# A change to a kernel

A Trainium2 kernel in raw Bass. Each change is traced through the code before it is run; then its result is given, and at the end why.

## The inputs

From the reference program:

~~~python
kernel_name = 'mk_adaln_ffn_d1_seqx_r8_5de5d0'
~~~

The reference program's inputs, by name, type and shape:

~~~text
x: float32 [32, 32, 256]
cond_2048: float32 [32, 256]
L0_cond_ada_w: float32 [256, 1536]
L0_cond_ada_b: float32 [1536]
L0_cond_qkv_w: float32 [256, 6144]
L0_cond_qkv_b: float32 [6144]
L0_cond_out_w: float32 [2048, 256]
L0_cond_out_b: float32 [256]
L0_cond_ffn_w1: float32 [256, 1024]
L0_cond_ffn_b1: float32 [1024]
L0_cond_ffn_w2: float32 [1024, 256]
L0_cond_ffn_b2: float32 [256]
L0_ffn_w1: float32 [1024, 256]
L0_ffn_g1: float32 [256]
L0_ffn_w2: float32 [1024, 256]
L0_ffn_g2: float32 [256]
L0_ffn_w3: float32 [256, 1024]
L0_ffn_g3: float32 [1024]
~~~

## The kernel

This version passes the check below. Parts that the changes do not touch are left out, as marked.

~~~python
from contextlib import ExitStack
import concourse.bass as bass
from concourse import mybir
F32 = mybir.dt.float32
F32R = mybir.dt.float32r
BF16 = mybir.dt.bfloat16
ALU = mybir.AluOpType
ACT = mybir.ActivationFunctionType
AX = mybir.AxisListType
P = 128
LN_EPS = 1e-6
RMS_EPS = 1e-8
QUANT_FLOOR = 1e-4
ROUND = 1.5 * 2.0 ** 23
ATANH_HALF = 0.5493061443340549
TERN_ORDER = (2, 0, 1)
FFN_STEPS = 34
class Count:
    def __init__(self, sem, start=0):
        self.sem, self.start, self.n = sem, start, 0
    def up(self, instruction):
        instruction.then_inc(self.sem, 1)
        self.n += 1
        return self.start + self.n
def adaln_bitffn(nc, x, cond, ada_w, ada_b, qkv_w, qkv_b, out_w, out_b, ffn_w1, ffn_b1, ffn_w2, ffn_b2,
                 w1, g1, w2, g2, w3, g3, out):
    NB, TB, D = x.shape
    T = NB * TB
    NT = T // P
    KD = D // P
    INNER = out_w.shape[0]
    DH = P
    H = INNER // DH
    HG = 4
    NG = H // HG
    GC = HG * DH
    MLP = ffn_w1.shape[1]
    MT = MLP // P
    BPT = P // TB
    SM_SCALE = float(DH) ** -0.5
    QT = 2 * P
    NQ = T // QT
    QB = QT // TB
    NPROJ = HG + 2
    HALVES = 2
    HW = GC // HALVES
    MC = MLP // 2
    x_d = x.rearrange("b t d -> (b t) d").rearrange("(n p) d -> p n d", p=P)
    out_d = out.rearrange("b t d -> (b t) d").rearrange("(n p) d -> p n d", p=P)
    adaw_d = ada_w.rearrange("(k p) c -> p k c", p=P)
    qkvw_d = qkv_w.rearrange("(k p) c -> p k c", p=P)
    wo_d = out_w.rearrange("(h p) c -> p h c", p=P)
    ffn1_d = ffn_w1.rearrange("(k p) c -> p k c", p=P)
    ffn2_d = ffn_w2.rearrange("(m p) c -> p m c", p=P)
    tern_d = [w1.rearrange("(n p) d -> p n d", p=P), w2.rearrange("(n p) d -> p n d", p=P),
              w3.rearrange("(n p) h -> p n h", p=P)]
    gate_rows_d = nc.dram_tensor("gate_rows_scratch", (NB, 2 * D), F32, kind="Internal").ap()
    gate_tiles_d = gate_rows_d.rearrange("(t j) c -> j t c", j=BPT)
    def row(ap1d, n=P):
        return ap1d.rearrange("(a c) -> a c", a=1).broadcast_to([n, ap1d.shape[0]])
    with ExitStack() as ctx:
        def sb(name, shape, dt=F32):
            return ctx.enter_context(nc.sbuf_tensor(name, shape, dt))
        def sem(name):
            return ctx.enter_context(nc.semaphore(name))
        ident = sb("ident", [P, P])
        ident_bf = sb("ident_bf", [P, P], BF16)
        ones = sb("ones", [P, P])
        minus_half = sb("minus_half", [P, 2])
        NBIAS = 6 * KD + 3 * H + MT
        bias_cols = sb("bias_cols", [P, NBIAS])
        QKVB, B1 = 6 * KD, 6 * KD + 3 * H
        cond_t = sb("cond_t", [P, KD, NB])
        ada_t = sb("ada_t", [P, 4 * KD, NB])
        xin = sb("xin", [P, NT, D])
        x1 = sb("x1", [P, KD, T])
        x1_hi = sb("x1_hi", [P, KD, QT], F32R)
        x1_lo = sb("x1_lo", [P, KD, QT], F32R)
        CH = 2 * KD * HW
        VW = KD * GC
        SLOT = HALVES * CH
        w_stage = sb("w_stage", [P, SLOT + VW])
        w_hi = sb("w_hi", [P, SLOT + VW], F32R)
        w_lo = sb("w_lo", [P, SLOT + VW], F32R)
        wo_stage = sb("wo_stage", [P, HG, D])
        wo_hi = sb("wo_hi", [P, HG, D], F32R)
        wo_lo = sb("wo_lo", [P, HG, D], F32R)
        f1_hi = sb("f1_hi", [P, KD, MLP], F32R)
        f1_lo = sb("f1_lo", [P, KD, MLP], F32R)
        f2_hi = sb("f2_hi", [P, MT, D], F32R)
        f2_lo = sb("f2_lo", [P, MT, D], F32R)
        q_t = sb("q_t", [P, HG, QT])
        k_t = sb("k_t", [P, HG, QT])
        v_sb = sb("v_sb", [P, 2, GC])
        scores = sb("scores", [P, 2, HG, TB])
        row_max = sb("row_max", [P, 2, HG])
        row_sum = sb("row_sum", [P, 2, HG])
        row_rec = sb("row_rec", [P, 2, HG])
        probs_t = sb("probs_t", [P, 2, HG, P])
        at_hi = sb("at_hi", [P, 2, HG, P], F32R)
        at_lo = sb("at_lo", [P, 2, HG, P], F32R)
        xa = sb("xa", [P, 2, D])
        gate1 = sb("gate1", [P, 2, D])
        gate2 = sb("gate2", [P, 2, D])
        out_b_row = sb("out_b_row", [P, D])
        bv_row = sb("bv_row", [P, INNER])
        b2_row = sb("b2_row", [P, D])
        g12_row = sb("g12_row", [P, 2, D])
        g3_row = sb("g3_row", [P, MLP])
        w12t = sb("w12t", [P, 2, KD, MLP], BF16)
        w3t = sb("w3t", [P, MT, D], BF16)
        bn = sb("bn", [P, NT, 6])
        mv = sb("mv", [P, NT, 2])
        var_eps = sb("var_eps", [P, NT])
        rstd = sb("rstd", [P, NT])
        abs_sum = sb("abs_sum", [P, 3])
        abs_mean = sb("abs_mean", [P, 3])
        thr = sb("thr", [P, 3, 2])
        ratio = sb("ratio", [P, 3, 2])
        alpha = sb("alpha", [P, 3])
        x2_hi = sb("x2_hi", [P, KD, QT], F32R)
        x2_lo = sb("x2_lo", [P, KD, QT], F32R)
        h_hi = sb("h_hi", [P, MT, QT], F32R)
        h_lo = sb("h_lo", [P, MT, QT], F32R)
        sq_sum = sb("sq_sum", [P, 2])
        mean_sq = sb("mean_sq", [P, 2])
        rms = sb("rms", [P, 2])
        amax = sb("amax", [P, 2, 2])
        qmax = sb("qmax", [P, 2, 2])
        qrec = sb("qrec", [P, 2, 2])
        qscale = sb("qscale", [P, 2, 2])
        deq = sb("deq", [P, 2, 2])
        hsq_sum = sb("hsq_sum", [P, 2])
        hmean_sq = sb("hmean_sq", [P, 2])
        hrms = sb("hrms", [P, 2])
        hamax = sb("hamax", [P, 2])
        hqmax = sb("hqmax", [P, 2])
# ... lines 138 to 141 left out
        TW = MLP * KD
# ... lines 143 to 161 left out
        late_hq = (late_rows[:, 0:2 * D].bitcast(BF16), x1[:, 1, 0:2 * D].bitcast(BF16))
        late_hqt = late_rows[:, 2 * D:4 * D].bitcast(BF16).rearrange("p (m t) -> p m t", m=MT)
        late_wo = [w[:, 0:HG * D].rearrange("p (h d) -> p h d", h=HG) for w in (w_hi, w_lo)]
        late_x2 = late_rows[:, 2 * D:4 * D].rearrange("p (k t) -> p k t", k=KD)
# ... lines 166 to 180 left out
        bank = [ctx.enter_context(nc.psum_tensor(f"bank{i}", [P, 512], F32)) for i in range(8)]
        proj_bank = bank[0:2]
        att_bank = bank[2:4]
        out_bank = bank[4]
        wide_bank = bank[5:7]
        turn_bank = bank[7]
        ffn2_bank = (turn_bank, wide_bank[0])
        late_z_banks = (wide_bank, proj_bank)
        late_hq_bank = (turn_bank, wide_bank[1])
        late_last_bank = att_bank
# ... lines 191 to 193 left out
        end_q_bank = out_bank
        end_z_banks = (proj_bank, wide_bank)
        end_half_bank = ((turn_bank, out_bank), proj_bank)
        ident_made = sem("ident_made")
        const_made = sem("const_made")
# ... lines 199 to 318 left out
        hq_kept = sem("hq_kept")
        last_mm = sem("last_mm")
        out_ready = sem("out_ready")
        out_sent = sem("out_sent")
        block = ctx.enter_context(nc.Block())
        @block.sync
        def _(sp):
            def load_qk(hg, c):
                for s in range(2):
                    c0 = s * INNER + hg * GC + c * HW
                    sp.dma_start(w_stage[:, c * CH + s * KD * HW:c * CH + (s + 1) * KD * HW].rearrange(
                        "p (k c) -> p k c", k=KD), qkvw_d[:, :, c0:c0 + HW]).then_inc(qkw_in[c], 16)
            def load_v(hg):
                c0 = 2 * INNER + hg * GC
                sp.dma_start(w_stage[:, SLOT:].rearrange("p (k c) -> p k c", k=KD),
                             qkvw_d[:, :, c0:c0 + GC]).then_inc(vw_in, 16)
            def load_next_qk(u, hg):
                for c in range(HALVES):
                    sp.wait_ge(qk_hi, HALVES * u + c + 1)
                    sp.wait_ge(qk_lo, HALVES * u + c + 1)
                    load_qk((hg + 1) % NG, c)
            def load_next_v(u, hg):
                sp.wait_ge(vw_hi, u + 1)
                sp.wait_ge(vw_lo, u + 1)
                load_v((hg + 1) % NG)
            def load_wo(hg):
                sp.dma_start(wo_stage[:, :, :], wo_d[:, hg * HG:(hg + 1) * HG, :]).then_inc(wo_in, 16)
            def load_next_wo(u, hg):
                sp.wait_ge(wo_hi_made, u + 1)
                sp.wait_ge(wo_lo_made, u + 1)
                load_wo((hg + 1) % NG)
            def load_gate(dst, i, Q, done):
                for j in range(BPT):
                    sp.dma_start(dst[j * TB:(j + 1) * TB, :, :],
                                 gate_tiles_d[j, bass.ds(2 * Q, 2), i * D:(i + 1) * D].unsqueeze(0).broadcast_to(
                                     [TB, 2, D])).then_inc(done, 16)
# ... lines 355 to 396 left out
            def store(b, t):
                sp.wait_ge(out_ready, 2 * b + t + 1)
                sp.dma_start(out_d[:, bass.ds(2 * b + t, 1), :], xin[:, bass.ds(2 * b + t, 1), :]).then_inc(out_sent, 16)
            sp.wait_ge(tern_turned, 2 * len(TERN_ORDER))
            sp.dma_start(g3_row[:, :], row(g3)).then_inc(g3_in, 16)
            def next_gate1(Q):
                sp.wait_ge(gate1_read, 2 * Q)
                load_gate(gate1, 0, Q, gate1_in)
            def next_gate2(Q):
                sp.wait_ge(gate2_read, 2 * Q)
                load_gate(gate2, 1, Q, gate2_in)
            with sp.Fori(0, NQ - 2) as g:
                Q = g + 1
# ... lines 410 to 418 left out
            Q = NQ - 1
# ... lines 420 to 433 left out
        def _(pe):
            def three_pass(dst, pairs, start=True, stop=True, late=None):
                hi = [(a, c) for a, b, c, d in pairs]
                left_lo = [(b, c) for a, b, c, d in pairs]
                right_lo = [(a, d) for a, b, c, d in pairs]
                seq = hi + (left_lo + right_lo if late is not None and late[0] == "rhs" else right_lo + left_lo)
                for i, (l, r) in enumerate(seq):
                    if late is not None and i == 2 * len(pairs):
                        pe.wait_ge(late[1], late[2])
                    mm = pe.matmul(dst, l, r, start=start and i == 0, stop=stop and i == len(seq) - 1)
                return mm
            def qk_unit(u, h, first=False, x1_late=None):
                c, r = h // (HG // HALVES), h % (HG // HALVES)
                if r == 0:
# ... lines 448 to 453 left out
                for s in range(2):
                    cols = [slice(c * CH + (s * KD + k) * HW + r * P, c * CH + (s * KD + k) * HW + (r + 1) * P)
                            for k in range(KD)]
                    mm = three_pass(proj_bank[h % 2][:, s * QT:(s + 1) * QT],
                                    [(w_hi[:, cols[k]], w_lo[:, cols[k]], x1_hi[:, k, :], x1_lo[:, k, :])
                                     for k in range(KD)], late=x1_late if s == 0 else None)
                mm.then_inc(projected, 1)
            def first_qk_unit(u, Q, first=False):
                pe.wait_ge(x1_hi_made, Q + 1)
                qk_unit(u, 0, first, ("rhs", x1_lo_made, Q + 1))
            def v_unit(u, t):
                if t == 0:
                    pe.wait_ge(vw_hi, u + 1)
                    pe.wait_ge(vw_lo, u + 1)
                pe.wait_ge(qk_kept, 2 * HG * u + 2 * HG - 2 + 2 * t)
                tok = slice(t * P, (t + 1) * P)
                cols = [slice(SLOT + k * GC, SLOT + (k + 1) * GC) for k in range(KD)]
                three_pass(proj_bank[t][:, :],
                           [(x1_hi[:, k, tok], x1_lo[:, k, tok], w_hi[:, cols[k]], w_lo[:, cols[k]])
                            for k in range(KD)]).then_inc(projected, 1)
            def score(u, t, first=False):
                pe.wait_ge(qk_kept, 2 * HG * (u + 1))
                if not first:
                    pe.wait_ge(at_lo_made, 2 * u - 1 + t)
                tok = slice(t * P, (t + 1) * P)
                for h in range(HG):
                    mm = pe.matmul(att_bank[t][:, h * P:(h + 1) * P], q_t[:, h, tok], k_t[:, h, tok],
                                   start=True, stop=True)
                mm.then_inc(scored, 1)
            def attend(u, t):
                pe.wait_ge(v_kept, 2 * u + t + 1)
                pe.wait_ge(probs_turned, BPT * (2 * u + t + 1))
                for h in range(HG):
                    mm = pe.matmul(att_bank[t][:, h * P:(h + 1) * P], v_sb[:, t, h * P:(h + 1) * P],
                                   probs_t[:, t, h, :], start=True, stop=True)
                mm.then_inc(attended, 1)
            def out_proj(u, t, hg, wo_hi=wo_hi, wo_lo=wo_lo):
                if t == 0:
                    pe.wait_ge(wo_hi_made, u + 1)
                    pe.wait_ge(wo_lo_made, u + 1)
                pe.wait_ge(at_hi_made, 2 * u + t + 1)
                three_pass(out_bank[:, t * D:(t + 1) * D],
                           [(at_hi[:, t, h, :], at_lo[:, t, h, :], wo_hi[:, h, :], wo_lo[:, h, :])
                            for h in range(HG)], start=(hg == 0 and t == 0), stop=(hg == NG - 1 and t == 1),
                           late=("lhsT", at_lo_made, 2 * u + t + 1)).then_inc(out_mm, 1)
            pe.wait_ge(ident_made, 2)
            pe.wait_ge(cond_in, 16)
            for k in range(KD):
                mm = pe.transpose(proj_bank[0][:, k * NB:(k + 1) * NB], cond_rows[:, k * P:(k + 1) * P], ident[0:NB, 0:NB])
            mm.then_inc(turned0, 1)
            def ada_cols(dst, first, loaded):
                for j in range(2 * KD):
                    if j % KD == 0:
                        pe.wait_ge(loaded[j // KD], 16)
                    for k in range(KD):
                        c0 = first + j * P
                        mm = pe.matmul(dst[:, j * NB:(j + 1) * NB], ada_w_sb[:, k, c0:c0 + P], cond_t[:, k, :],
                                       start=(k == 0), stop=(k == KD - 1))
                mm.then_inc(ada_mm, 1)
            def x_turn(Q, slot, dst):
                pe.wait_ge(xn_ready, 2 * (Q + 1))
                for k in range(KD):
                    for j in range(2):
                        mm = pe.transpose(dst[:, k * QT + j * P:k * QT + (j + 1) * P],
                                          xn[:, 2 * slot + j, k * P:(k + 1) * P], ident[:, :])
                mm.then_inc(x_turned, 1)
            pe.wait_ge(cols_made, 1)
            ada_cols(proj_bank[1], 0, ada1_in)
            pe.wait_ge(bias_in, 48)
            pe.transpose(att_bank[0][:, 0:NBIAS], bias_rows, ident[0:NBIAS, 0:NBIAS]).then_inc(turned0, 1)
            side = wide_bank[1]
            def gates():
                pe.wait_ge(ada_made, 2)
                for j, c0 in enumerate((2 * D, 5 * D)):
                    for k in range(KD):
                        mm = pe.matmul(side[0:NB, j * D:(j + 1) * D], cond_t[:, k, :], ada_w_sb[:, k, c0:c0 + D],
                                       start=(k == 0), stop=(k == KD - 1))
                mm.then_inc(gate_mm, 1)
            def tern_total(p):
                i = TERN_ORDER[p]
                pe.wait_ge(abs_ready, p + 1)
                if p == 0:
                    pe.wait_ge(gate_rows_made, 1)
                else:
                    pe.wait_ge(abs_read, p)
                pe.matmul(side[:, i:i + 1], ones[:, :], abs_sum[:, i:i + 1], start=True, stop=True).then_inc(abs_total, 1)
# ... lines 540 to 584 left out
            def x2_turn(b, dst=turn_bank):
                pe.wait_ge(xn2_ready, 2 * b + 2)
                for k in range(KD):
                    for j in range(2):
                        mm = pe.transpose(dst[:, k * QT + j * P:k * QT + (j + 1) * P],
                                          xn2[:, j, k * P:(k + 1) * P], ident[:, :])
                mm.then_inc(x2_turned, 1)
            def end_x2_turn(b, t, dst):
                pe.wait_ge(xn2_ready, 2 * b + t + 1)
                for k in range(KD):
                    mm = pe.transpose(dst[:, k * P:(k + 1) * P], xn2[:, t, k * P:(k + 1) * P], ident[:, :])
                mm.then_inc(x2_turned, 1)
            def ffn1(b, banks=wide_bank, end=False):
                pe.wait_ge(f1_lo_made, KD)
                if end:
# ... lines 600 to 613 left out
            def ffn2(b, t):
                pe.wait_ge(h_hi_made, (MT // 2) * (b + 1))
                pe.wait_ge(f2_lo_made, 2)
                pe.wait_ge(x2_scaled, b + 1)
                tok = slice(t * P, (t + 1) * P)
                three_pass(ffn2_bank[t][:, 0:D],
                           [(h_hi[:, m, tok], h_lo[:, m, tok], f2_hi[:, m, :], f2_lo[:, m, :])
                            for m in range(MT)],
                           late=("lhsT", h_lo_made, (MT // 2) * (b + 1)) if t == 0 else None).then_inc(ffn2_mm, 1)
# ... lines 623 to 636 left out
            def q_turn(b, t, bank=turn_bank):
                pe.wait_ge(q_ready, 2 * b + t + 1)
                pe.wait_ge(ffn2_read, 2 * b + 1)
                if t == 1:
                    pe.wait_ge(q_kept, 2 * b + 1)
                dst = bank[:, t * D:(t + 1) * D].bitcast(BF16)
                for i in range(2):
                    for k in range(KD):
                        mm = pe.transpose(dst[:, (i * KD + k) * P:(i * KD + k + 1) * P],
                                          q_bf[:, t, i, k * P:(k + 1) * P], ident_bf[:, :])
                mm.then_inc(q_turned, 1)
            def z_product(b, t, c, banks=wide_bank, read=None):
                if c == 0:
                    pe.wait_ge(q_kept, 2 * b + t + 1)
                if read is not None:
                    pe.wait_ge(h_ready, 4 * b + read)
                for i in range(2):
                    for k in range(KD):
                        mm = pe.matmul(banks[i][:, :], qt_bf[:, t, i * KD + k, :], w12t[:, i, k, c * MC:(c + 1) * MC],
                                       start=(k == 0), stop=(k == KD - 1))
                mm.then_inc(z_mm, 1)
            def hq_turn(b, t, dst=turn_bank, rows=hq_bf, late=False):
                pe.wait_ge(hq_ready, 2 * b + t + 1)
                if late:
                    pe.wait_ge(h_ready, 4 * b + 4)
                elif t == 0:
                    pe.wait_ge(q_kept, 2 * b + 2)
                else:
                    pe.wait_ge(hq_kept, 2 * b + 1)
                for m in range(MT):
                    mm = pe.transpose(dst[:, :].bitcast(BF16)[:, m * P:(m + 1) * P], rows[:, m * P:(m + 1) * P],
                                      ident_bf[:, :])
                mm.then_inc(hq_turned, 1)
            def last_product(b, t, dst, rows=hqt_bf):
                pe.wait_ge(hq_kept, 2 * b + t + 1)
                for m in range(MT):
                    mm = pe.matmul(dst[:, 0:D], rows[:, m, :], w3t[:, m, :], start=(m == 0), stop=(m == MT - 1))
                mm.then_inc(last_mm, 1)
            with pe.Fori(0, NQ - 2) as g:
                u = NG * (g + 1)
# ... lines 677 to 759 left out
                    for t in range(2):
                        score(u, t)
                else:
                    for t in range(2):
                        attend(u - 1, t)
                    v_unit(u, 0)
                    for t in range(2):
                        score(u, t)
                    v_unit(u, 1)
                    for t in range(2):
                        out_proj(u - 1, t, hg - 1)
                    q_turn(a, 0)
            attend(u, 0)
            pe.wait_ge(ffn2_read, 2 * b)
            z_product(a, 0, 0, late_z_banks[0])
            attend(u, 1)
            for t in range(2):
                out_proj(u, t, NG - 1, *late_wo)
            pe.wait_ge(v_kept, 2 * (u + 1))
            z_product(a, 0, 1, late_z_banks[1])
            q_turn(a, 1)
            z_product(a, 1, 0, late_z_banks[0], read=1)
            for t in range(2):
                end_x2_turn(b, t, end_x2_bank[t])
            z_product(a, 1, 1, late_z_banks[1], read=2)
            ffn1(b, end_ffn1_bank, True)
            end_ffn2(b)
            for t in range(2):
                hq_turn(a, t, late_hq_bank[t], late_hq[t], late=True)
            for t in range(2):
                last_product(a, t, late_last_bank[t], (late_hqt, hqt_bf)[t])
            q_turn(b, 0, end_q_bank)
            z_product(b, 0, 0, end_z_banks[0])
            pe.wait_ge(ffn2_read, 2 * b + 2)
            pe.wait_ge(hq_kept, 2 * a + 2)
            z_product(b, 0, 1, end_z_banks[1])
            q_turn(b, 1, end_q_bank)
            for c in range(2):
                z_product(b, 1, c, end_z_banks[c], read=c + 1)
            rows = (hq_bf, late_hq[0])
            def half_turn(t, i):
                if t == 1 and i == 1:
                    pe.wait_ge(last_half_ready, 1)
                else:
                    pe.wait_ge(half_ready, 2 * t + i + 1)
                for m in range(MT // 2):
                    c0 = (i * MT // 2 + m) * P
                    mm = pe.transpose(end_half_bank[t][i][:, 0:D].bitcast(BF16)[:, m * P:(m + 1) * P],
                                      rows[t][:, c0:c0 + P], ident_bf[:, :])
                mm.then_inc(half_turned, 1)
            def half_product(t, i):
                if t == 1 and i == 1:
                    pe.wait_ge(last_half_kept, 1)
                else:
                    pe.wait_ge(half_kept, 2 * t + i + 1)
                for m in range(i * MT // 2, (i + 1) * MT // 2):
                    mm = pe.matmul(late_last_bank[t][:, 0:D], (hqt_bf, late_hqt)[t][:, m, :], w3t[:, m, :],
                                   start=(m == 0), stop=(m == MT - 1))
                if i == 1:
                    mm.then_inc(last_mm, 1)
            pe.wait_ge(out_ready, 2 * b)
            for i in range(2):
                half_turn(0, i)
            for i in range(2):
                half_product(0, i)
            pe.wait_ge(h_ready, 4 * b + 3)
            for i in range(2):
                half_turn(1, i)
            for i in range(2):
                half_product(1, i)
        @block.vector
        def _(dve):
            own = Count(startup_steps)
            def after(n):
                dve.wait_ge(startup_steps, n)
            dve.wait_ge(ident_made, 2)
            dve.tensor_copy(ident_bf[:, :], ident[:, :]).then_inc(ident_bf_made, 1)
            def x_stats(i):
                dve.wait_ge(x_in[i], 16)
                for t in (2 * i, 2 * i + 1):
                    n = own.up(dve.bn_stats(bn[:, t, :], xin[:, t, :]))
                for t in (2 * i, 2 * i + 1):
                    after(n)
                    n = own.up(dve.bn_aggr(mv[:, t, :], bn[:, t, :]))
                after(n)
                dve.tensor_scalar(var_eps[:, 2 * i:2 * i + 2], mv[:, 2 * i:2 * i + 2, 1], LN_EPS, None,
                                  ALU.add).then_inc(var_ready, 1)
            def x_norm(Q, slot, col):
                dve.wait_ge(rstd_ready, Q + 1)
                for t in range(2):
                    dve.tensor_scalar(xn[:, 2 * slot + t, :].unsqueeze(1), xin[:, bass.ds(2 * Q + t, 1), :],
                                      mv[:, col + t, 0:1], rstd[:, col + t:col + t + 1], ALU.subtract,
                                      ALU.mult).then_inc(xn_ready, 1)
            def x1_condition(Q, j):
                return ada_t[:, j:j + KD, bass.ds(Q * QB, QB)].unsqueeze(3).broadcast_to([P, KD, QB, TB])
            def x1_place(place):
                return x1[:, :, place * QT:(place + 1) * QT].rearrange("p k (b t) -> p k b t", b=QB)
            def x1_scale(Q, src, place):
                dve.wait_ge(x_turned, Q + 1)
                s4 = src[:, :].rearrange("p (k b t) -> p k b t", k=KD, b=QB)
                dve.tensor_tensor(x1_place(place), s4, x1_condition(Q, KD), ALU.mult).then_inc(x1_scaled, 1)
            def x1_shift(Q, place):
                dve.wait_ge(x1_scaled, Q + 1)
                dve.tensor_tensor(x1_place(place), x1_place(place), x1_condition(Q, 0), ALU.add).then_inc(x1_ready, 1)
            def x1_split(Q, place):
                src = x1[:, :, place * QT:(place + 1) * QT]
                dve.tensor_copy(x1_hi[:, :, :], src).then_inc(x1_hi_made, 1)
                dve.wait_ge(x1_hi_made, Q + 1)
                dve.tensor_tensor(x1_lo[:, :, :], src, x1_hi[:, :, :].bitcast(F32), ALU.subtract).then_inc(x1_lo_made, 1)
            def ada_columns(i, src):
                dve.wait_ge(ada_mm, i + 1)
                dst = ada_t[:, 2 * KD * i:2 * KD * (i + 1), :]
                first = 3 * KD * i
                n = own.up(dve.tensor_tensor(
                    dst, src[:, 0:2 * KD * NB].rearrange("p (j b) -> p j b", j=2 * KD),
                    bias_cols[:, first:first + 2 * KD].unsqueeze(2).broadcast_to([P, 2 * KD, NB]), ALU.add))
                after(n)
                dve.tensor_scalar(dst[:, KD:, :], dst[:, KD:, :], 1.0, None, ALU.add).then_inc(ada_made, 1)
            def split_qk(u, c, first=False):
                s = slice(c * CH, (c + 1) * CH)
                dve.wait_ge(qkw_in[c], 32 * (u + 1))
                if not first:
                    dve.wait_ge(projected, NPROJ * (u - 1) + 2 * (c + 1))
                dve.tensor_copy(w_hi[:, s], w_stage[:, s]).then_inc(qk_hi, 1)
            def split_v(u, first=False):
                dve.wait_ge(vw_in, 16 * (u + 1))
                if not first:
                    dve.wait_ge(projected, NPROJ * u)
                dve.tensor_copy(w_hi[:, SLOT:], w_stage[:, SLOT:]).then_inc(vw_hi, 1)
            def split_wo(u):
                dve.wait_ge(wo_in, 16 * (u + 1))
                dve.wait_ge(out_mm, 2 * u)
                dve.tensor_copy(wo_hi[:, :, :], wo_stage[:, :, :]).then_inc(wo_hi_made, 1)
            def tern_thresholds(p):
                i = TERN_ORDER[p]
                mean = abs_mean[:, i:i + 1]
                dve.wait_ge(abs_total, p + 1)
                dve.tensor_scalar(mean, wide_bank[1][:, i:i + 1], 1.0 / (MLP * D), None, ALU.mult).then_inc(abs_read, 1)
                dve.wait_ge(abs_read, p + 1)
                for j, sign in enumerate((ATANH_HALF, -ATANH_HALF)):
                    n = own.up(dve.tensor_scalar(thr[:, i, j:j + 1], mean, RMS_EPS, sign, ALU.add, ALU.mult))
                after(n)
            def tern_ratio():
                n = own.up(dve.tensor_scalar(ratio[:, :, 0], abs_mean[:, :], -1.0, 1.0, ALU.mult, ALU.add))
                after(n)
                n = own.up(dve.reciprocal(ratio[:, :, 1], ratio[:, :, 0]))
                after(n)
                n = own.up(dve.tensor_scalar(ratio[:, :, 0], abs_mean[:, :], 1.0, None, ALU.add))
                after(n)
                dve.tensor_tensor(ratio[:, :, 0], ratio[:, :, 0], ratio[:, :, 1], ALU.mult).then_inc(ratio_ready, 1)
            def tern_make(p):
                i, dst = TERN_ORDER[p], tern[p % 2]
                if p >= 2:
                    dve.wait_ge(tern_turned, 2 * (p - 1))
                n = own.up(dve.tensor_scalar(dst, tern_stage[i], thr[:, i, 1:2], None, ALU.is_lt))
                after(n)
                dve.scalar_tensor_tensor(dst, tern_stage[i], thr[:, i, 0:1], dst, ALU.is_gt,
                                         ALU.subtract).then_inc(tern_ready, 1)
            def keep_v(u, hg, t, first=False):
                dve.wait_ge(projected, NPROJ * u + HG + t + 1)
                if not first:
                    dve.wait_ge(attended, 2 * u - 1 + t)
                dve.tensor_tensor(v_sb[:, t, :], proj_bank[t][:, :], bv_row[:, hg * GC:(hg + 1) * GC],
                                  ALU.add).then_inc(v_kept, 1)
            def softmax_shift(u, t):
                sc = scores[:, t, :, :]
                dve.wait_ge(gathered, BPT * (2 * u + t + 1))
                dve.tensor_reduce(row_max[:, t, :], sc, AX.X, ALU.max).then_inc(max_ready, 1)
                dve.wait_ge(max_ready, 2 * u + t + 1)
                dve.tensor_tensor(sc, sc, row_max[:, t, :].unsqueeze(2).broadcast_to([P, HG, TB]),
                                  ALU.subtract).then_inc(shifted, 1)
# ... lines 931 to 943 left out
            def softmax(u):
                for t in range(2):
                    softmax_shift(u, t)
                for t in range(2):
                    softmax_norm(u, t)
            def at_low(u, t):
                dve.wait_ge(at_hi_made, 2 * u + t + 1)
                dve.tensor_tensor(at_lo[:, t, :, :], att_bank[t][:, :].rearrange("p (h c) -> p h c", h=HG),
                                  at_hi[:, t, :, :].bitcast(F32), ALU.subtract).then_inc(at_lo_made, 1)
            dve.wait_ge(turned0, 1)
            dve.tensor_copy(cond_t[:, :, :].rearrange("p k b -> p (k b)"),
                            proj_bank[0][:, 0:KD * NB]).then_inc(cols_made, 1)
            x_stats(0)
            x_norm(0, 0, 0)
# ... lines 958 to 960 left out
            dve.wait_ge(cols_made, 2)
            ada_columns(0, proj_bank[1])
            dve.wait_ge(ada_made, 1)
            x1_scale(0, turn_bank, 0)
# ... lines 965 to 1022 left out
            def ffn_after(n):
                dve.wait_ge(ffn_steps, n)
# ... lines 1025 to 1041 left out
            def variance(steps, col, made):
                for c in (col, col + 1):
                    n = steps.up(dve.bn_aggr(mv[:, c, :], bn[:, c, :]))
                    ffn_after(n)
                    dve.tensor_scalar(var_eps[:, c:c + 1], mv[:, c, 1:2], LN_EPS, None, ALU.add).then_inc(made, 1)
            def next_x_stats(Q, steps):
                n = None
                for t in range(2):
                    if n is not None:
                        ffn_after(n)
                    n = steps.up(dve.bn_stats(bn[:, 2 + t, :], xin[:, bass.ds(2 * Q + t, 1), :].rearrange(
                        "p a d -> p (a d)")))
                variance(steps, 2, next_var_ready)
# ... lines 1055 to 1077 left out
            def end_ffn_residual(b, t, xa):
                dve.wait_ge(ffn2_mm, 2 * b + t + 1)
                dve.tensor_tensor(ffn_tmp, end_ffn2_bank[t][:, 0:D], gate2[:, t, :], ALU.mult).then_inc(ffn2_read, 1)
                dve.wait_ge(end_bias_made, 2)
                dve.wait_ge(ffn2_read, 2 * b + t + 1)
                dve.tensor_tensor(xa[:, t, :], xa[:, t, :], ffn_tmp, ALU.add).then_inc(xc_ready, 1)
                dve.wait_ge(xc_ready, 2 * b + t + 1)
            def x2_norm(b, t, xa=xa, parts=1):
                dve.wait_ge(rstd2_ready, b + (t + 1 if parts == 2 else 1))
                dve.tensor_scalar(xn2[:, t, :], xa[:, t, :], mv[:, t, 0:1], rstd[:, t:t + 1], ALU.subtract,
                                  ALU.mult).then_inc(xn2_ready, 1)
            def x2_scale(b, src=turn_bank):
                dve.wait_ge(x2_turned, b + 1)
                def cols(j):
                    return ada_t[:, 2 * KD + j:3 * KD + j, bass.ds(b * QB, QB)].unsqueeze(3).broadcast_to([P, KD, QB, TB])
                d4 = x2.rearrange("p k (b t) -> p k b t", b=QB)
                s4 = src[:, :].rearrange("p (k b t) -> p k b t", k=KD, b=QB)
                dve.tensor_tensor(d4, s4, cols(KD), ALU.mult).then_inc(x2_scaled, 1)
                dve.wait_ge(x2_scaled, b + 1)
                dve.tensor_tensor(d4, d4, cols(0), ALU.add).then_inc(x2_ready, 1)
            def end_x2_scale(b, src):
                def cols(j, t):
                    batches = bass.ds(b * QB + t * BPT, BPT)
                    return ada_t[:, 2 * KD + j:3 * KD + j, batches].unsqueeze(3).broadcast_to([P, KD, BPT, TB])
# ... lines 1102 to 1113 left out
            def x2_low(made, n, x2=x2, tok=slice(0, QT)):
                dve.wait_ge(made, n)
                dve.tensor_tensor(x2_lo[:, :, tok], x2[:, :, tok], x2_hi[:, :, tok].bitcast(F32),
                                  ALU.subtract).then_inc(x2_lo_made, 1)
            def h_high(b, j):
                dve.wait_ge(gelu_done, MT * b + 2 * j + 2)
                dve.tensor_copy(h_hi[:, 2 * j:2 * j + 2, :], hf[:, 2 * j:2 * j + 2, :]).then_inc(h_hi_made, 1)
            def ffn_residual(b, t):
                if t == 0:
                    dve.wait_ge(gate2_in, 16 * BPT * (b + 1))
                dve.wait_ge(ffn2_mm, 2 * b + t + 1)
                dve.tensor_tensor(ffn_tmp, ffn2_bank[t][:, 0:D], b2_row[:, :], ALU.add).then_inc(ffn2_read, 1)
                dve.wait_ge(ffn2_read, 2 * b + t + 1)
                dve.tensor_tensor(ffn_tmp, ffn_tmp, gate2[:, t, :], ALU.mult).then_inc(gate2_read, 1)
                dve.wait_ge(gate2_read, 2 * b + t + 1)
                dve.tensor_tensor(xa[:, t, :], xa[:, t, :], ffn_tmp, ALU.add).then_inc(xc_ready, 1)
                dve.wait_ge(xc_ready, 2 * b + t + 1)
            def quantise_mean(b, t):
                dve.wait_ge(sq_ready, 2 * b + t + 1)
                dve.tensor_scalar(mean_sq[:, t:t + 1], sq_sum[:, t:t + 1], 1.0 / D, RMS_EPS, ALU.mult,
                                  ALU.add).then_inc(ms_ready, 1)
            def quantise_amax(t, steps):
                return steps.up(dve.tensor_reduce(amax[:, t, :], xg[:, t], AX.X, ALU.max, apply_absolute_value=True))
            def quantise_max(b, t, steps, xa=xa):
                n = steps.up(dve.tensor_tensor(xg[:, t], xa[:, t, :].unsqueeze(1).broadcast_to([P, 2, D]),
                                               g12_row[:, :, :], ALU.mult))
                quantise_mean(b, t)
                ffn_after(n)
                return quantise_amax(t, steps)
# ... lines 1143 to 1157 left out
            def quantise_round(b, t, steps, maxima):
                ffn_after(quantise_scales(b, t, steps, maxima))
                for i in range(2):
                    dve.tensor_scalar(xg[:, t, i, :], xg[:, t, i, :], qscale[:, t, i:i + 1], ROUND, ALU.mult,
                                      ALU.add).then_inc(q_rounded, 1)
            def hidden(b, t, c, banks=wide_bank, h_sb=h_sb):
                cols = slice(c * MC, (c + 1) * MC)
                dve.wait_ge(silu_done, 4 * b + 2 * t + c + 1)
                dve.scalar_tensor_tensor(h_sb[:, t, cols], banks[1][:, :], deq[:, t, 1:2], swish[:, cols],
                                         ALU.mult, ALU.mult).then_inc(h_ready, 1)
            def hidden_mean(b, t):
                dve.wait_ge(hsq_ready, 2 * b + t + 1)
                dve.tensor_scalar(hmean_sq[:, t:t + 1], hsq_sum[:, t:t + 1], 1.0 / MLP, RMS_EPS, ALU.mult,
                                  ALU.add).then_inc(hms_ready, 1)
            def weigh(h, g, dst, steps):
                ffn_after(steps.up(dve.tensor_tensor(dst, h, g, ALU.mult)))
            def hidden_max(t, steps, h_sb=h_sb):
                return steps.up(dve.tensor_reduce(hamax[:, t:t + 1], h_sb[:, t, :], AX.X, ALU.max,
                                                  apply_absolute_value=True))
# ... lines 1177 to 1191 left out
            def hidden_round(b, t, steps, maximum, h_sb=h_sb):
                h = h_sb[:, t, :]
                ffn_after(hidden_scales(b, t, steps, maximum))
                dve.tensor_scalar(h, h, hqscale[:, t:t + 1], ROUND, ALU.mult, ALU.add).then_inc(hq_rounded, 1)
            def output(b, t, bank):
                tile = xin[:, bass.ds(2 * b + t, 1), :]
                dve.wait_ge(last_mm, 2 * b + t + 1)
                dve.scalar_tensor_tensor(tile, bank[:, 0:D].unsqueeze(1), hdeq[:, t:t + 1], tile,
                                         ALU.mult, ALU.add).then_inc(out_ready, 1)
# ... lines 1201 to 1365 left out
            def h_split(j):
                m = slice(2 * j, 2 * j + 2)
                h_high(b, j)
                dve.wait_ge(h_hi_made, (MT // 2) * b + j + 1)
                dve.tensor_tensor(h_lo[:, m, :], hf[:, m, :], h_hi[:, m, :].bitcast(F32), ALU.subtract).then_inc(h_lo_made, 1)
# ... lines 1371 to 1414 left out
            dve.wait_ge(half_turned, 4)
            dve.tensor_copy(late_hqt[:, MT // 2:, :], end_half_bank[1][1][:, 0:D].bitcast(BF16).rearrange(
                "p (m t) -> p m t", m=MT // 2)).then_inc(last_half_kept, 1)
            for t in range(2):
                output(b, t, late_last_bank[t])
        @block.scalar
        def _(act):
# ... lines 1422 to 1425 left out
            def keep_qk(u, hg, h):
                act.wait_ge(projected, NPROJ * u + h + 1)
                for s, dst in enumerate((q_t, k_t)):
                    c = QKVB + s * H + hg * HG + h
                    act.activation(dst[:, h, :], proj_bank[h % 2][:, s * QT:(s + 1) * QT], ACT.Identity,
                                   bias=bias_cols[:, c:c + 1]).then_inc(qk_kept, 1)
            def gather(u, t):
                act.wait_ge(scored, 2 * u + t + 1)
                src = att_bank[t][:, :].rearrange("p (h c) -> p h c", h=HG)
                for j in range(BPT):
                    r = slice(j * TB, (j + 1) * TB)
                    act.copy(scores[r, t, :, :], src[r, :, r]).then_inc(gathered, 1)
            def exponent(u, t):
                act.wait_ge(shifted, 2 * u + t + 1)
                act.activation(scores[:, t, :, :], scores[:, t, :, :], ACT.Exp, scale=SM_SCALE).then_inc(exp_done, 1)
            def at_high(u, t):
                act.wait_ge(attended, 2 * u + t + 1)
                act.copy(at_hi[:, t, :, :], att_bank[t][:, :].rearrange("p (h c) -> p h c", h=HG)).then_inc(at_hi_made, 1)
            def keep_and_exponent(u, hg):
                keep_qk(u, hg, 0)
                exponent(u - 1, 0)
                keep_qk(u, hg, 1)
                exponent(u - 1, 1)
                keep_qk(u, hg, 2)
                keep_qk(u, hg, 3)
            def load_table(function):
                act.activation(table_dump[:, :], ident[:, 0:1], function).then_inc(table_loaded, 1)
            def high_wo(u, first=False):
                act.wait_ge(wo_in, 16 * (u + 1))
                if not first:
                    act.wait_ge(out_mm, 2 * u)
                act.copy(wo_hi[:, :, :], wo_stage[:, :, :]).then_inc(wo_hi_made, 1)
            def tern_abs(p):
                i = TERN_ORDER[p]
                act.wait_ge(tern_in[i], 16)
                if p >= 1:
                    act.wait_ge(abs_ready, p)
                if p == 2:
                    act.wait_ge(tern_ready, 1)
                act.activation(abs_dump[p], tern_stage[i], ACT.Abs, accum_out=abs_sum[:, i:i + 1]).then_inc(abs_ready, 1)
# ... lines 1466 to 1472 left out
            def tern_keep(p):
                i = TERN_ORDER[p]
                for b in range(2):
                    act.wait_ge(tern_turned, 2 * p + b + 1)
                    src = (wide_bank[0], turn_bank)[b][:, :].bitcast(BF16)
                    if i < 2:
                        ins = act.copy(w12t[:, i, b, :], src)
                    else:
                        ins = act.copy(w3t[:, :, b * P:(b + 1) * P], src.rearrange("p (m c) -> p m c", m=MT))
                    ins.then_inc(tern_kept, 1)
            def high_f1(k):
                act.wait_ge(f1_in[k], 16)
                act.copy(f1_hi[:, k, :], f1_stage[k]).then_inc(f1_hi_made, 1)
            keep_and_exponent(1, 1)
            for t in range(2):
# ... lines 1488 to 1511 left out
            for j in range(2):
                m = slice(j * MT // 2, (j + 1) * MT // 2)
                act.copy(f2_hi[:, m, :], f2_stage.rearrange("p (m c) -> p m c", m=MT)[:, m, :]).then_inc(f2_hi_made, 1)
            for t in range(2):
                gather(3, t)
            def x2_high(b):
                act.wait_ge(x2_ready, b + 1)
                act.copy(x2_hi[:, :, :], x2).then_inc(x2_hi_made, 1)
            def gelu(b, banks=wide_bank, tiles=range(MT)):
                act.wait_ge(f2_lo_made, 2)
                for m in tiles:
                    act.wait_ge(ffn1_mm, (MT // 2) * b + m // 2 + 1)
                    act.activation(hf[:, m, :], banks[m // 2 % 2][:, (m % 2) * QT:(m % 2 + 1) * QT], ACT.Gelu,
                                   bias=bias_cols[:, B1 + m:B1 + m + 1]).then_inc(gelu_done, 1)
            def square(b, t, xa=xa):
                act.wait_ge(xc_ready, 2 * b + t + 1)
                if t == 1:
                    act.wait_ge(sq_ready, 2 * b + 1)
                act.activation(sq_dump, xa[:, t, :], ACT.Square, accum_out=sq_sum[:, t:t + 1]).then_inc(sq_ready, 1)
            def convert(b, t, rounded=q_rounded, n=None):
                act.wait_ge(rounded, 2 * (2 * b + t + 1) if n is None else n)
                act.activation(q_bf[:, t], xg[:, t], ACT.Copy, bias=-ROUND).then_inc(q_ready, 1)
            def keep_q(b, t, bank=turn_bank):
                act.wait_ge(q_turned, 2 * b + t + 1)
                act.copy(qt_bf[:, t, :, :], bank[:, t * D:(t + 1) * D].bitcast(BF16).rearrange(
                    "p (j t) -> p j t", j=2 * KD)).then_inc(q_kept, 1)
            def silu(b, t, c, banks=wide_bank):
                act.wait_ge(z_mm, 4 * b + 2 * t + c + 1)
                if t == 1:
                    act.wait_ge(h_ready, 4 * b + c + 1)
                act.activation(swish[:, c * MC:(c + 1) * MC], banks[0][:, :], ACT.Silu,
                               scale=deq[:, t, 0:1]).then_inc(silu_done, 1)
            def square_hidden(b, t, h_sb=h_sb, dump=hsq_dump):
                act.wait_ge(h_ready, 4 * b + 2 * t + 2)
                act.wait_ge(q_ready, 2 * b + 2)
                if t == 1:
                    act.wait_ge(hsq_ready, 2 * b + 1)
                act.activation(dump, h_sb[:, t, :], ACT.Square, accum_out=hsq_sum[:, t:t + 1]).then_inc(hsq_ready, 1)
            def convert_hidden(b, t):
                act.wait_ge(hq_rounded, 2 * b + t + 1)
                if t == 1:
                    act.wait_ge(hq_turned, 2 * b + 1)
                act.activation(hq_bf, h_sb[:, t, :], ACT.Copy, bias=-ROUND).then_inc(hq_ready, 1)
            def keep_hq(b, t, src=turn_bank, dst=hqt_bf, shared=True):
                act.wait_ge(hq_turned, 2 * b + t + 1)
                if t == 1 and shared:
                    act.wait_ge(last_mm, 2 * b + 1)
                act.copy(dst, src[:, :].bitcast(BF16).rearrange("p (m t) -> p m t", m=MT)).then_inc(hq_kept, 1)
            with act.Fori(0, NQ - 2) as g:
                u = NG * (g + 1)
# ... lines 1562 to 1616 left out
                    gather(u + 3, t)
            a, b = NQ - 2, NQ - 1
            for hg in range(NG):
                u = NG * b + hg
                keep_and_exponent(u, hg)
                if hg == 3:
                    square(a, 1)
                if hg == 1:
                    load_table(ACT.Gelu)
                    x2_high(a)
                for t in range(2):
                    at_high(u - 1, t)
                if hg == 1:
                    gelu(a)
                    load_table(ACT.Exp)
                if hg == NG - 1:
                    act.wait_ge(wo_in, 16 * (u + 1))
                    act.copy(late_wo[0], wo_stage[:, :, :]).then_inc(wo_hi_made, 1)
                for t in range(2):
                    gather(u, t)
                if hg == 2:
                    square(a, 0)
            for t in range(2):
                exponent(u, t)
            convert(a, 0, x_rounded, 2)
            load_table(ACT.Silu)
            keep_q(a, 0)
            convert(a, 1, x_rounded, 4)
            at_high(u, 0)
            silu(a, 0, 0, late_z_banks[0])
            at_high(u, 1)
            silu(a, 0, 1, late_z_banks[1])
            keep_q(a, 1)
            square_hidden(a, 0, late_h, late_dump)
            for c in range(2):
                silu(a, 1, c, late_z_banks[c])
            load_table(ACT.Gelu)
            gelu(b, end_ffn1_bank, range(2))
            square_hidden(a, 1, late_h, late_dump)
            gelu(b, end_ffn1_bank, range(2, MT))
            load_table(ACT.Silu)
            for t in range(2):
                act.wait_ge(pool_rounded, t + 1)
                act.activation(late_hq[t], late_h[:, t, :], ACT.Copy, bias=-ROUND).then_inc(hq_ready, 1)
            square(b, 0, late_xa)
            for t in range(2):
                keep_hq(a, t, late_hq_bank[t], (late_hqt, hqt_bf)[t], shared=False)
            convert(b, 0, q_rounded, 4 * a + 2)
            square(b, 1, late_xa)
            act.wait_ge(last_mm, 2 * a + 2)
            keep_q(b, 0, end_q_bank)
            silu(b, 0, 0, end_z_banks[0])
            convert(b, 1, q_rounded, 4 * a + 4)
            silu(b, 0, 1, end_z_banks[1])
            keep_q(b, 1, end_q_bank)
            square_hidden(b, 0)
            for c in range(2):
                silu(b, 1, c, end_z_banks[c])
            square_hidden(b, 1)
            for c in range(2):
                half = slice(c * MC, (c + 1) * MC)
                act.wait_ge(pool_rounded, 2 + c + 1)
                act.activation(hq_bf[:, half], late_weighted[:, 0, half], ACT.Copy, bias=-ROUND).then_inc(
                    half_ready, 1)
            def keep_half(t, i):
                act.wait_ge(half_turned, 2 * t + i + 1)
                act.copy((hqt_bf, late_hqt)[t][:, i * MT // 2:(i + 1) * MT // 2, :],
                         end_half_bank[t][i][:, 0:D].bitcast(BF16).rearrange("p (m t) -> p m t", m=MT // 2)).then_inc(half_kept, 1)
            for i in range(2):
                keep_half(0, i)
            act.wait_ge(hq_rounded, 2 * a + 1)
            act.activation(late_hq[0][:, 0:MC], late_weighted[:, 1, 0:MC], ACT.Copy, bias=-ROUND).then_inc(half_ready, 1)
            keep_half(1, 0)
        @block.gpsimd
        def _(pool):
            pool.memset(ident[:, :], 0.0).then_inc(ident_made, 1)
            pool.wait_ge(ident_made, 1)
            pool.affine_select(out=ident[:, :], in_=ident[:, :], compare_op=ALU.not_equal, fill=1.0, base=0,
                               pattern=[[-1, P]], channel_multiplier=1).then_inc(ident_made, 1)
            pool.memset(minus_half[:, :], -0.5).then_inc(const_made, 1)
            pool.memset(ones[:, :], 1.0).then_inc(const_made, 1)
            pool.memset(probs_t[:, :, :, :].rearrange("p a b c -> p (a b c)"), 0.0).then_inc(probs_zeroed, 1)
            pool.wait_ge(const_made, 2)
            def inv_sqrt(dst, src, made):
                pool.tensor_tensor(dst, src, minus_half[:, 0:src.shape[1]], ALU.pow).then_inc(made, 1)
            def x_rstd(i):
                pool.wait_ge(var_ready, i + 1)
                inv_sqrt(rstd[:, 2 * i:2 * i + 2], var_eps[:, 2 * i:2 * i + 2], rstd_ready)
            def low_half(u, c):
                s = slice(c * CH, (c + 1) * CH)
                pool.wait_ge(qk_hi, HALVES * u + c + 1)
                pool.tensor_tensor(w_lo[:, s], w_stage[:, s], w_hi[:, s].bitcast(F32), ALU.subtract).then_inc(qk_lo, 1)
            def low_qk(u):
                for c in range(HALVES):
                    low_half(u, c)
            def low_v(u):
                pool.wait_ge(vw_hi, u + 1)
                pool.tensor_tensor(w_lo[:, SLOT:], w_stage[:, SLOT:], w_hi[:, SLOT:].bitcast(F32),
                                   ALU.subtract).then_inc(vw_lo, 1)
            def low_wo(u, wo_hi=wo_hi, wo_lo=wo_lo):
                pool.wait_ge(wo_hi_made, u + 1)
                pool.tensor_tensor(wo_lo[:, :, :], wo_stage[:, :, :], wo_hi[:, :, :].bitcast(F32),
                                   ALU.subtract).then_inc(wo_lo_made, 1)
            def low_f1(k):
                pool.wait_ge(f1_hi_made, k + 1)
                pool.tensor_tensor(f1_lo[:, k, :], f1_stage[k], f1_hi[:, k, :].bitcast(F32),
                                   ALU.subtract).then_inc(f1_lo_made, 1)
            x_rstd(0)
            low_qk(0)
            x_rstd(1)
            low_v(0)
            low_qk(1)
            low_v(1)
            low_wo(0)
            for u in range(1, NG):
                low_qk(u + 1)
                if u + 1 < NG:
                    low_v(u + 1)
                    low_wo(u)
                if u >= 2:
                    low_f1(u - 2)
            def x2_rstd(b):
                pool.wait_ge(var2_ready, 2 * b + 2)
                inv_sqrt(rstd[:, 0:2], var_eps[:, 0:2], rstd2_ready)
            def h_low(b):
                for j in range(MT // 2):
                    m = slice(2 * j, 2 * j + 2)
                    pool.wait_ge(h_hi_made, (MT // 2) * b + j + 1)
                    pool.tensor_tensor(h_lo[:, m, :], hf[:, m, :], h_hi[:, m, :].bitcast(F32),
                                       ALU.subtract).then_inc(h_lo_made, 1)
            def rms_of(b, t):
                pool.wait_ge(ms_ready, 2 * b + t + 1)
                inv_sqrt(rms[:, t:t + 1], mean_sq[:, t:t + 1], rms_ready)
            def hidden_rms(b, t):
                pool.wait_ge(hms_ready, 2 * b + t + 1)
                inv_sqrt(hrms[:, t:t + 1], hmean_sq[:, t:t + 1], hrms_ready)
            with pool.Fori(0, NQ - 2) as g:
                u = NG * (g + 1)
                low_v(u)
                low_wo(u - 1)
                pool.wait_ge(next_var_ready, 2 * (g + 1))
# ... lines 1758 to 1838 left out
_INS = ["x", "cond_2048", "L0_cond_ada_w", "L0_cond_ada_b", "L0_cond_qkv_w", "L0_cond_qkv_b", "L0_cond_out_w",
        "L0_cond_out_b", "L0_cond_ffn_w1", "L0_cond_ffn_b1", "L0_cond_ffn_w2", "L0_cond_ffn_b2", "L0_ffn_w1",
        "L0_ffn_g1", "L0_ffn_w2", "L0_ffn_g2", "L0_ffn_w3", "L0_ffn_g3"]
_OUT = ((32, 32, 256), "float32")
def kernel(**inputs):
    import numpy as np
    import concourse.bacc as bacc
    from concourse.bass_utils import run_bass_kernel_spmd
    nc = bacc.Bacc("TRN2", target_bir_lowering=False, num_devices=1)
    arrays, args = {}, []
    for name in _INS:
        a = np.ascontiguousarray(inputs[name])
        arrays[f"in_{name}"] = a
        args.append(nc.dram_tensor(f"in_{name}", a.shape, mybir.dt.from_np(a.dtype), kind="ExternalInput").ap())
    shape, dtype = _OUT
    args.append(nc.dram_tensor("out_0", shape, mybir.dt.from_np(np.dtype(dtype)), kind="ExternalOutput").ap())
# ... lines 1855 to 1858 left out
~~~

## The check

Each version is built for the chip and then run in the instruction-level simulator with its race detector on. The run must end, and the outputs must be finite and agree with the reference within bounds. A version can fail by a data race, a semaphore race, a deadlock, NaN or inf, wrong values, a read of memory that it has not written, or a refusal by the build. The simulator fills memory that was never written with NaN and refuses most reads of bytes that still belong to an earlier tile. The race detector takes semaphore waits and drains, with what follows from them, as order. Queue order serves between TensorE's matmuls and transposes, except in the row-tile case below; on another engine it does not order a compute instruction's write after an earlier compute instruction's read, whatever the distance. It also counts as data races, when nothing orders them, two engines on one PSUM bank and 32-partition quadrant, reads included; two matmuls from different row tiles of one tiling mode into one bank and quadrant; and two Pool instructions in which different Q7 cores both read or both write the same 16 partitions, the cores being counted from each operand's start partition. A wait on an engine's compute instruction covers its earlier compute instructions. Most reads of SBUF or PSUM bytes last written under another tensor's name are refused, padding included.

## Change 1, to the kernel above

~~~diff
--- before.py
+++ after.py
@@ -64,6 +64,7 @@
         def sem(name):
             return ctx.enter_context(nc.semaphore(name))
         ident = sb("ident", [P, P])
+        w8 = nc.alloc_sbuf_tensor_at("w8", [P, 4, 256], mybir.dt.float8e4, offset=16512)
         ident_bf = sb("ident_bf", [P, P], BF16)
         ones = sb("ones", [P, P])
         minus_half = sb("minus_half", [P, 2])
@@ -827,6 +828,12 @@
                 half_turn(1, i)
             for i in range(2):
                 half_product(1, i)
+            for m in range(4):
+                mm = pe.matmul(proj_bank[0][:, 0:256], late_hqt[:, m, :], w8[:, m, :], start=(m == 0), stop=(m == 3))
+            mm.then_inc(last_mm, 1)
+            for m in range(4):
+                mm = pe.matmul(proj_bank[0][:, :], late_hqt[:, m, :], w8[:, 0:2, :], start=(m == 0), stop=(m == 3))
+            mm.then_inc(last_mm, 1)
         @block.vector
         def _(dve):
             own = Count(startup_steps)
@@ -1684,6 +1691,7 @@
                          end_half_bank[t][i][:, 0:D].bitcast(BF16).rearrange("p (m t) -> p m t", m=MT // 2)).then_inc(half_kept, 1)
             for i in range(2):
                 keep_half(0, i)
+            act.copy(w8[:, 0, 0:128], end_half_bank[0][0][:, 0:64].bitcast(BF16), saturate=False)
             act.wait_ge(hq_rounded, 2 * a + 1)
             act.activation(late_hq[0][:, 0:MC], late_weighted[:, 1, 0:MC], ACT.Copy, bias=-ROUND).then_inc(half_ready, 1)
             keep_half(1, 0)
~~~

### Trace

1. The diff, hunk by hunk.
 - Hunk 1 adds `w8`, `[P, 4, 256]` float8e4, 4 × 256 × 1 = 1024 bytes per partition, pinned at byte offset 16512 (bytes 16512 to 17536).
 - Hunk 2 adds, at the end of the PE program, four matmuls into `proj_bank[0][:, 0:256]` reading `w8[:, m, :]`, then four into `proj_bank[0][:, :]` reading `w8[:, 0:2, :]`. Each group ends with one increment of `last_mm`.
 - Hunk 3 adds one ScalarE copy from `end_half_bank[0][0][:, 0:64].bitcast(BF16)` into `w8[:, 0, 0:128]`, with no increment.

2. Shapes. `MC` columns fill a 512-column bank in `z_product`, so MLP is 1024 and MT is 8. D is 256, KD is 2. The copy source is 64 fp32 words seen as 128 bf16, and the destination is 128 fp8: counts agree. `late_hqt` is `[P, 8, 128]` bf16, so m = 0..3 is inside it. The first group's output is 256 columns, the second's moving operand is 2 × 256 = 512 columns for 512 fp32, exactly one bank. Both respect the one-bank limit that the Trainium skill gives for a matmul output.

3. Is ScalarE's copy legal and ordered against its source? It reads `turn_bank`, from PSUM, and writes SBUF; the Trainium skill allows ScalarE a PSUM read of any dtype at element alignment. `half_turn(0, 0)` wrote 4 × 128 bf16 there, covering words 0 to 255. `keep_half(0, 0)` waited for `half_turned` 1 before the copy. Later PE writes go to `proj_bank` and `att_bank`, not to `turn_bank`. This place is in order.

4. Does the copy's write reach PE safely, without its own increment? PE's `half_product(1, 0)` does `pe.wait_ge(half_kept, 2 * t + i + 1)` = 3. The third increment is on `keep_half(1, 0)`, which ScalarE issues after the new copy, and a wait on an engine's compute instruction covers its earlier compute instructions. PE takes that wait before the new matmuls, so the 128 written bytes are ordered.

5. `late_hqt[:, 0:4, :]` is written by `keep_half(1, 0)`, covered by the same wait. `proj_bank[0]` is `end_half_bank[1][0]`; its reader is again `keep_half(1, 0)`. The DVE read of `end_half_bank[1][1]` concerns `proj_bank[1]`. `output` reads `att_bank`. No bank conflict appears.

6. Do two more `last_mm` increments upset a wait? `half_product(0, 1)` and `half_product(1, 1)` bring it to 2b + 1 and 2b + 2. The last printed waits are `dve.wait_ge(last_mm, 2 * b + t + 1)`, at most 2b + 2. The additions bring 2b + 3 and 2b + 4, later on the same queue, and matmuls complete in program order by the Trainium skill. The old thresholds keep their old increments.

7. Who writes the bytes of `w8` that PE reads? By hand: m = 0 reads `w8[:, 0, 0:256]`, bytes 0 to 255 of the tensor. The sole write under the name is `w8[:, 0, 0:128]`, bytes 0 to 127. Bytes 128 to 255 are unwritten as `w8`, already in the first matmul. m = 1 reads 256 to 511, m = 2 512 to 767, m = 3 768 to 1023: none written. The second group reads 0 to 511, of which 384 are unwritten. No printed line writes another part, and left-out lines of the passing kernel cannot name `w8`, which is new.

8. Could the pinned place hold valid data instead? If the 16 KiB scratch ends at 16384, byte 16512 lies near `ident`, `ident_bf` and `ones`, written under those names. These matmuls' read of bytes last written under another tensor's name is refused; untouched bytes would be never-written memory. Both readings give the same class. As for the copy's 128 bytes, if they fall in `ident`, the printed PE reads of `ident` (`end_x2_turn`) precede `half_turn(0, 0)`, which the copy waits behind.

9. Could the build refuse first? bf16 stationary with fp8 moving, the pinned allocation and `saturate=False` are builder matters; the Trainium skill does not say that such a mix is refused. The values are quantised integers, so the copy itself offers no clear NaN. Neither point can be settled as a failure on the printed lines.

10. Weighing: ordering, banks and `last_mm` hold. The certain fault, on every schedule, is the first new matmul reading `w8[:, 0, 128:256]`, which nothing wrote under that name. A builder refusal is only possible. The forecast is a refused read of unwritten or foreign bytes. The unused results in `proj_bank[0]` look like an appended experiment, but the rest of the kernel still computes its output.

Verdict before the run: it reads memory that it has not written, or goes out of bounds (chance of passing: 3 in 100).

### Result

The version read memory that it had not written, or went out of bounds.

~~~text
RuntimeError: Attempt to read data for sbuf tensor w8_49 (id: 7) accessed memory that's potentially conflicting with
  - ident (line 63, 
~~~

## Trying a fix

Steps 7 and 8 found it: `w8_49` is read where `ident`, the name the cut message gives, lies. The pin at 16512 and the copy that writes only 128 of the 1024 bytes are at fault. A repair needs bytes of its own name, all written; `scores` has 1024 and is dead after the last `attend`.

~~~diff
--- before.py
+++ after.py
@@ -65,5 +65,4 @@
             return ctx.enter_context(nc.semaphore(name))
         ident = sb("ident", [P, P])
-        w8 = nc.alloc_sbuf_tensor_at("w8", [P, 4, 256], mybir.dt.float8e4, offset=16512)
         ident_bf = sb("ident_bf", [P, P], BF16)
         ones = sb("ones", [P, P])
@@ -95,4 +94,6 @@
         v_sb = sb("v_sb", [P, 2, GC])
         scores = sb("scores", [P, 2, HG, TB])
+        w8 = scores[:, :, :, :].rearrange("p a b c -> p (a b c)").bitcast(mybir.dt.float8e4).rearrange(
+            "p (m c) -> p m c", m=4)
         row_max = sb("row_max", [P, 2, HG])
         row_sum = sb("row_sum", [P, 2, HG])
@@ -1692,5 +1693,7 @@
             for i in range(2):
                 keep_half(0, i)
-            act.copy(w8[:, 0, 0:128], end_half_bank[0][0][:, 0:64].bitcast(BF16), saturate=False)
+            for i in range(2):
+                act.copy(w8[:, 2 * i:2 * i + 2, :], end_half_bank[0][i][:, 0:D].bitcast(BF16).rearrange(
+                    "p (m c) -> p m c", m=2), saturate=False)
             act.wait_ge(hq_rounded, 2 * a + 1)
             act.activation(late_hq[0][:, 0:MC], late_weighted[:, 1, 0:MC], ACT.Copy, bias=-ROUND).then_inc(half_ready, 1)
~~~

Two copies of 512 values fill all 1024 bytes, and the third `half_kept` orders them before the new matmuls. ScalarE waited for `attended` after PE waited for `probs_turned`, so the old uses of `scores` are likely over, and no space is added. The risks are a left-out late view of `scores`, a left-out reader that `probs_turned` does not cover, and the fp8 bitcast. They weigh less than the cleared fault. Chance of passing: 80 in 100.

The patched version passed the check.

The run confirms that `w8` as a view of `scores`, written whole by two copies, passes; no chip run was made. The patch cures the fault. It gives up the pinned place and the separate tensor, and the copy grows from 128 to 1024 values. That `scores` "is dead after the last `attend`" guesses at left-out lines; the pass bears it out for this check. Neither the move nor the fuller copies were tested alone.

## Why change 1 failed

The deciding rule is the check's: most reads of bytes last written under another tensor's name are refused. Before the change the printed SBUF tensors came from `nc.sbuf_tensor` through `sb`, with no fixed offset.

If tensors start at 16384, `ident` covers 16384 to 16896, and the first new matmul's upper 128 bytes, 16640 to 16768, were last written by Pool's `affine_select`. The printed part of the message names no instruction, so that this matmul is the reader is likely.

On a chip the matmuls would take stale bytes as fp8, but no printed line reads `proj_bank[0]` afterwards, so on the printed lines `out` is unharmed (not run).

The trace in hindsight. Steps 7 and 8 decided it. Step 8 left two readings open; the message settles the one with another tensor's bytes, and a base of 16384 remains an assumption that fits. Step 9's doubt is settled too: the failing version got through the build to a refused read with its pinned allocation, and the patched version, without the pin, keeps bf16 with fp8 and `saturate=False` and passes. Steps 3 to 6 held: the patched version keeps those waits and increments. No second fault showed.

To carry over. When a tensor is pinned at a fixed offset, work out which allocated tensors share its bytes, and check that every byte that any instruction reads, under the new name or an old one, was last written under that same name.
